# A change to a kernel

A Trainium2 kernel in Tile. Each change is traced through the code before it is run; then its result is given, and at the end why.

## The inputs

From the reference program:

~~~python
kernel_name = 'mk_xattn_seq_d1_seqx_r2_f32fa6'
~~~

The reference program's inputs, by name, type and shape:

~~~text
x: float32 [2, 2048, 640]
ctx_768: float32 [2, 128, 384]
L0_xattn_Wq: float32 [640, 640]
L0_xattn_Wk: float32 [384, 640]
L0_xattn_Wv: float32 [384, 640]
L0_xattn_Wq_ca: float32 [4, 640]
L0_xattn_Wk_ca: float32 [384, 640]
L0_xattn_Wv_ca: float32 [384, 640]
L0_xattn_Wout: float32 [640, 640]
L0_xattn_b_out: float32 [640]
~~~

## The kernel

This version passes the check below. Parts that the changes do not touch are left out, as marked.

~~~python
from contextlib import ExitStack
import concourse.bass as bass
import concourse.tile as tile
from concourse import mybir
from concourse.masks import make_identity
from concourse._compat import with_exitstack
F32 = mybir.dt.float32
AF = mybir.ActivationFunctionType
ALU = mybir.AluOpType
AX = mybir.AxisListType
P = 128
HEADS = 8
T = 4
WITHIN = "within"
class TensorInOrder:
    def __init__(self, tc):
        self.tc, self.us = tc, 0.0
    def matmul(self, out, lhsT, rhs, **kw):
        ins = self.tc.nc.tensor.matmul(out, lhsT, rhs, **kw)
        self.tc.keep_in_program_order(ins)
        n = 1
        for size in rhs.shape[1:]:
            n *= size
        if min(lhsT.shape[0], lhsT.shape[1]) <= 32:
            self.us += (n / 1.2 + 97) / 2e3
        elif min(lhsT.shape[0], lhsT.shape[1]) <= 64:
            self.us += (n / 1.2 + 54) / 1e3
        else:
            self.us += 2 * max(n / 1.2, 109) / 1e3
    def transpose(self, out, in_, ident):
        ins = self.tc.nc.tensor.transpose(out, in_, ident)
        self.tc.keep_in_program_order(ins)
        self.us += 0.109
class Fill:
    def __init__(self, done, *parts):
        self.done, self.parts, self.open, self.us = done, list(parts), False, 0.0
    def add(self, *parts):
        self.parts += parts
    def blocked(self):
        return not self.parts or any(
            not w() if callable(w) else w not in self.done
            for w in getattr(self.parts[0], "needs", ())
        )
    def step(self, pe):
        if self.blocked():
            return False
        before = pe.us
        at = next(self.parts[0], self)
        self.us += pe.us - before
        self.open = at is WITHIN
        if at is self:
            self.parts.pop(0)
        return True
class Stage:
    def __init__(self, done, what, gen, *needs):
        self.done, self.what, self.gen, self.needs = done, what, gen, needs
    def __iter__(self):
        return self
    def __next__(self):
        self.needs = ()
        try:
            return next(self.gen)
        except StopIteration:
            self.done.add(self.what)
            raise
class Slots:
    def __init__(self, done, pool, number):
        self.done, self.pool = done, pool
        self.users = [set() for _ in range(number)]
    def free(self, n):
        return lambda: sum(u <= self.done for u in self.users) >= n
    def tile(self, shape, name, users):
        at = next(i for i, u in enumerate(self.users) if u <= self.done)
        self.users[at] = set(users)
        return self.pool.tile(shape, F32, tag=f"slot{at}", name=name)
class Mix:
    def __init__(self, pe, *fills):
        self.pe, self.fills, self.at = pe, [[f, w, f.us] for f, w in fills], None
    def step(self):
        if self.at is not None and self.at.open:
            return self.at.step(self.pe)
        for f, w, us in sorted(self.fills, key=lambda x: (x[0].us - x[2]) / x[1]):
            if f.step(self.pe):
                self.at = f
                return True
        return False
    def run(self, us=None):
        while us is None or us > 0:
            before = self.pe.us
            if not self.step():
                return 0.0
            if us is not None:
                us -= self.pe.us - before
        return us
    def until(self, done, what):
        while what not in done:
            for f, _, _ in self.fills:
                if any(getattr(p, "what", None) == what for p in f.parts):
                    while self.at is not None and self.at is not f and self.at.open:
                        self.at.step(self.pe)
                    self.at = f
                    if not f.step(self.pe):
                        assert what in done or self.step(), what
                    break
            else:
                assert what in done, what
@with_exitstack
def kernel_body(
# ... lines 109 to 114 left out
    Wv: bass.AP,
    Wq_ca: bass.AP,
    Wk_ca: bass.AP,
    Wv_ca: bass.AP,
    Wout: bass.AP,
    b_out: bass.AP,
    out: bass.AP,
):
    nc = tc.nc
    pe = TensorInOrder(tc)
    B, S, H = x.shape
    NTOK, CAD = enc.shape[1], enc.shape[2]
    NK = NTOK - T
    D = H // HEADS
    NCH = H // P
    NCC = CAD // P
    NST = S // P
    NSB = S // 512
    HALF = H // 2
    SCALE = float(D) ** -0.5
    NUM, DEN = CAD - 1, S - 1
    T1 = T - 1
    Y = HEADS * T1
    D2 = 2 * D
    R = D2 - P
    G = 32
    ONE = Y + T
    const = ctx.enter_context(tc.tile_pool(name="const", bufs=1))
    xrow = ctx.enter_context(tc.tile_pool(name="xrow", bufs=3))
    xqp = ctx.enter_context(tc.tile_pool(name="xqp", bufs=1))
    hbm = ctx.enter_context(tc.tile_pool(name="hbm", bufs=2, space=bass.MemoryType.DRAM))
    done = set()
    slots = Slots(done, xqp, NSB + 1)
    ps_m = ctx.enter_context(tc.tile_pool(name="ps_m", bufs=3, space=bass.MemoryType.PSUM))
    ps_a = ctx.enter_context(tc.tile_pool(name="ps_a", bufs=1, space=bass.MemoryType.PSUM))
    matmul = pe.matmul
    transpose = pe.transpose
    ps_turns = [ps_m]
    ps_turn = [0]
    def mm_tile(name, pool=None):
        if pool is None:
            pool = ps_turns[ps_turn[0] % len(ps_turns)]
            ps_turn[0] += 1
        return pool.tile([P, 512], F32, tag="mm", name=name)
    on = ["A"]
    turn = [0]
    def evacuate(dst, src):
        turn[0] += 1
        if on[0][turn[0] % len(on[0])] == "A":
            nc.scalar.copy(dst, src)
        else:
            nc.vector.tensor_copy(dst, src)
    ident = const.tile([P, P], F32, name="ident")
    make_identity(nc, ident)
    def band(t, pattern, width, base=0):
        nc.gpsimd.memset(t, 1.0)
        nc.gpsimd.affine_select(
            out=t, in_=t, compare_op=ALU.is_ge, fill=0.0,
            base=base, pattern=pattern, channel_multiplier=1,
        )
        nc.gpsimd.affine_select(
            out=t, in_=t, compare_op=ALU.is_ge, fill=0.0,
            base=width - 1 - base, pattern=[[-a, n] for a, n in pattern], channel_multiplier=-1,
        )
    side = const.tile([P, 2], F32, name="side")
    band(side, [[-D, 2]], D)
    quarter = const.tile([P, 4], F32, name="quarter")
    band(quarter, [[-R, 4]], R)
    halves = const.tile([P, 2], F32, name="halves")
    nc.gpsimd.tensor_tensor(halves, quarter[:, :2], quarter[:, 2:], ALU.add)
    ones4 = const.tile([P, 4], F32, name="ones4")
    band(ones4, [[-G, 4]], 1, -ONE)
    ones = const.tile([P, 1], F32, name="ones")
    nc.vector.tensor_reduce(ones, ones4, AX.X, ALU.add)
    VH = 2 * R
    VR = D - VH
    side2 = const.tile([P, 2], F32, name="side2")
    band(side2, [[-VH, 2]], VH)
    eighth = const.tile([P, HEADS], F32, name="eighth")
    band(eighth, [[-VR, HEADS]], VR)
    s2f = const.tile([P, NCC, HEADS, T], F32, name="s2f")
    nc.gpsimd.memset(s2f, 0.0)
    wq_sb = const.tile([P, NCH, H], F32, name="wq_sb")
    wq4 = const.tile([P, NCH, P], F32, name="wq4")
    wout_sb = const.tile([P, NCH, H], F32, name="wout_sb")
    bias_sb = const.tile([P, H], F32, name="bias_sb")
    wyz = const.tile([P, B, 4, 2, G], F32, name="wyz")
    wyz4 = const.tile([P, B, 4, G], F32, name="wyz4")
    nc.gpsimd.memset(wyz, 0.0)
    nc.gpsimd.memset(wyz4, 0.0)
    kpad = const.tile([P, B, 3 * 4, NK], F32, name="kpad")
    vpad = [const.tile([P, HEADS, VH + 2 * VR], F32, name=f"vpad_{b}") for b in range(B)]
    y_sb = const.tile([P, NST, HEADS, G], F32, name="y_sb")
    w2_sb = const.tile([B * HEADS * T, H], F32, name="w2_sb")
    p2pad = const.tile([P, NCC, B, HEADS, T], F32, name="p2pad")
    cap = ctx.enter_context(tc.tile_pool(name="cap", bufs=1))
    small = ctx.enter_context(tc.tile_pool(name="small", bufs=3))
    sp_stack = ExitStack()
    sp = sp_stack.enter_context(tc.tile_pool(name="setup", bufs=1))
    STEPS = P * NUM // DEN + 1
    steps = sp.tile([P, NST, STEPS], F32, name="steps")
    nc.gpsimd.memset(steps, 1.0)
    first = sp.tile([P, NST], F32, name="first")
    for st in range(NST):
        q0 = st * P * NUM // DEN
        nc.vector.memset(first[:, st : st + 1], float(q0))
        nc.gpsimd.affine_select(
            out=steps[:, st], in_=steps[:, st], compare_op=ALU.is_ge, fill=0.0,
            base=NUM * P * st - DEN * (q0 + 1), pattern=[[-DEN, STEPS]], channel_multiplier=NUM,
        )
    counted = sp.tile([P, NST], F32, name="counted")
    nc.vector.tensor_reduce(counted, steps, AX.X, ALU.add)
    nc.vector.tensor_tensor(counted, counted, first, ALU.add)
    query = const.tile([P, NST], mybir.dt.uint32, name="query")
    nc.vector.tensor_copy(query, counted)
    ctx_sb = sp.tile([NTOK, B, CAD], F32, name="ctx_sb")
    nc.sync.dma_start(ctx_sb, enc.rearrange("b t c -> t b c"))
    wqca_sb = sp.tile([T, H], F32, name="wqca_sb")
    nc.sync.dma_start(wqca_sb, Wq_ca)
    def by_chunk(t):
        g = t.rearrange("p (c d) -> p c d", c=4)
        return g[:, :, :P], g[:, :, P:]
    def load_x(b, st, name):
        t = xrow.tile([P, H], F32, tag="x", name=f"{name}_{b}_{st}")
        nc.sync.dma_start(t, x[b, st * P : (st + 1) * P, :])
        return t
    def block_rows(name):
        return xrow.tile([P, 4 * H], F32, tag="xz", name=name, bufs=1)
    ca0 = const.tile([P, 2, CAD], F32, name="ca0")
    def load_ca(b):
        nc.gpsimd.memset(ca0, 0.0)
        for g in range(4):
            for u in range(2):
                row = G * g + Y
                nc.gpsimd.dma_start(ca0[row : row + T, u, :], enc[b, NK:, :])
    load_ca(0)
    def load_grouped(dst, w):
        nc.sync.dma_start(dst[:, :4, :], w.rearrange("(c r) n -> r c n", c=4)[:P])
        for g in range(4):
            nc.sync.dma_start(dst[R * g : R * (g + 1), 4, :], w[D2 * g + P : D2 * (g + 1), :])
    w_c = {}
    def load_w(name, w):
        w_c[name] = sp.tile([P, NCC, H], F32, tag="w", name=f"w_{name}", bufs=3)
        nc.sync.dma_start(w_c[name], w.rearrange("(c p) n -> p c n", p=P))
    rows_of = block_rows("xz").rearrange("p (k n) -> p k n", k=4)
    for st in range(4):
        most, rest = by_chunk(x[0, st * P : (st + 1) * P, :])
        t = rows_of[:, st]
        nc.sync.dma_start(t[:, : 4 * P].rearrange("p (c d) -> p c d", c=4), most)
        nc.sync.dma_start(t[:, 4 * P :].rearrange("p (g d) -> p g d", g=4), rest)
        if st == 2:
            load_grouped(wq_sb, Wq)
    load_w("kca", Wk_ca)
    load_w("k", Wk)
    def columns(t, last):
        nc.vector.tensor_copy(
            last.rearrange("p n (g d) -> p n g d", g=4),
            t.rearrange("p n (g d) -> p n g d", g=4)[:, :, :, P:],
        )
        return lambda i, c: t[:, i, D2 * c : D2 * c + P] if c < 4 else last[:, i, :]
    ctxT = sp.tile([P, NCC, B, NTOK], F32, name="ctxT")
    caT = sp.tile([P, NCC, B * T], F32, name="caT")
    wqcaT = sp.tile([P, NCH, T], F32, name="wqcaT")
    def setup_first():
        for cc in range(NCC):
            pt = mm_tile(f"pt_ctx_{cc}")
            for b in range(B):
                transpose(
                    pt[:, b * NTOK : (b + 1) * NTOK], ctx_sb[:, b, cc * P : (cc + 1) * P], ident
                )
            evacuate(ctxT[:, cc, :, :].rearrange("p b t -> p (b t)"), pt[:, : B * NTOK])
        nc.vector.tensor_copy(
            caT.rearrange("p c (b t) -> p c b t", b=B), ctxT[:, :, :, NK:]
        )
        pw = mm_tile("pt_wqca")
        rest = sp.tile([T, P], F32, name="wqca_rest")
        nc.vector.tensor_copy(rest.rearrange("p (g d) -> p g d", g=4), by_chunk(wqca_sb)[1])
        for c in range(NCH):
            src = wqca_sb[:, D2 * c : D2 * c + P] if c < 4 else rest
            transpose(pw[:, c * T : (c + 1) * T], src, ident[:T, :T])
        nc.vector.tensor_copy(wqcaT.rearrange("p c t -> p (c t)"), pw[:, : NCH * T])
        spread_yz(wqcaT.rearrange("p (c x) t -> p c x t", x=1).to_broadcast([P, NCH, B, T]), Y)
    def spread_yz(w, k0):
        k1 = k0 + w.shape[3]
        for b in range(B):
            for j in range(2):
                nc.vector.tensor_scalar(
                    wyz[:, b, :, j, k0:k1], w[:, :4, b, :], side[:, j : j + 1], None, ALU.mult
                )
                nc.vector.tensor_scalar(
                    wyz4[:, b, 2 * j + 1, k0:k1], w[:, 4, b, :], halves[:, j : j + 1], None,
                    ALU.mult,
                )
    wq_of = columns(wq_sb, wq4)
    def setup_a2():
        mask = sp.tile([P, NCH, HEADS], F32, tag="mask", name="mask")
# ... lines 311 to 314 left out
        kca_of = columns(w_c["kca"], sp.tile([P, NCC, P], F32, tag="w4", name="kca4"))
        p2 = mm_tile("p2_kca")
# ... lines 317 to 327 left out
        flat = sp.tile([P, NCH, B, T], F32, name="flat_kca")
        nc.vector.tensor_copy(flat.rearrange("p c b t -> p (c b t)"), p2[:, : NCH * B * T])
        diff = sp.tile([P, NCH, B, T1], F32, name="diff_kca")
# ... lines 331 to 333 left out
        blk = sp.tile([P, NCH, B, HEADS, T1], F32, tag="blk", name="blk_kca")
# ... lines 335 to 342 left out
        for i in range(NCH):
            wqT = sp.tile([P, NCH, P], F32, tag="wqT", name=f"wqT_{i}", bufs=2)
# ... lines 345 to 366 left out
    def setup_keys():
        load_w("v", Wv)
        k_of = columns(w_c["k"], sp.tile([P, NCC, P], F32, tag="w4", name="k4"))
        for c in range(NCH):
# ... lines 371 to 380 left out
            for i in range(2 if c < 4 else 4):
                of = side[:, i : i + 1] if c < 4 else quarter[:, i : i + 1]
                nc.vector.tensor_scalar(kpad[:, :, 2 * c + i, :], pk3, of, None, ALU.mult)
            yield
    def setup_values():
        by_head = Wout.rearrange("(c j d) n -> j d c n", c=4, j=2)
        for j in range(2):
            nc.sync.dma_start(wout_sb[VH * j : VH * (j + 1), :4, :], by_head[j, :VH])
        for h in range(HEADS):
            nc.sync.dma_start(
                wout_sb[VR * h : VR * (h + 1), 4, :], Wout[D * h + VH : D * (h + 1), :]
            )
        nc.sync.dma_start(bias_sb, b_out[None, :].to_broadcast([P, H]))
        vca = sp.tile([B * T, NCH * P], F32, name="vca")
        def spread(dst, src, u):
            s4 = src.rearrange("p (h d) -> p h d", h=4)
            d4 = dst[:, 4 * u : 4 * u + 4, :]
            evacuate(d4[:, :, :VH], s4[:, :, :VH])
            for j in range(2):
                evacuate(
                    d4.rearrange("p (g j) d -> p g j d", j=2)[
                        :, :, j, VH + VR * j : VH + VR * (j + 1)
                    ],
                    s4.rearrange("p (g j) d -> p g j d", j=2)[:, :, j, VH:],
                )
        for u in range(2):
            pv = mm_tile(f"pvca_{u}")
            for cc in range(NCC):
                matmul(
                    pv[: B * T, :HALF],
                    caT[:, cc, :],
                    w_c["vca"][:, cc, u * HALF : (u + 1) * HALF],
                    start=(cc == 0),
                    stop=(cc == NCC - 1),
                )
            s4 = pv[: B * T, :HALF].rearrange("p (h d) -> p h d", h=4)
            evacuate(
                vca[:, : 4 * P].rearrange("p (h d) -> p h d", d=VH)[:, 4 * u : 4 * u + 4],
                s4[:, :, :VH],
            )
            evacuate(
# ... lines 422 to 425 left out
        pt = mm_tile("pt_vca")
# ... lines 427 to 431 left out
        vcaT = sp.tile([P, NCH, B, T], F32, name="vcaT")
        evacuate(vcaT.rearrange("p c b t -> p (c b t)"), pt[:, : NCH * B * T])
        mask = sp.tile([P, NCH, HEADS], F32, tag="mask", name="mask_v")
# ... lines 435 to 438 left out
        blk = sp.tile([P, NCH, B, HEADS, T], F32, tag="blk", name="blk_vca")
        for b in range(B):
            nc.vector.tensor_tensor(
                blk[:, :, b, :, :],
                vcaT[:, :, b, :].unsqueeze(2).to_broadcast([P, NCH, HEADS, T]),
                mask.unsqueeze(3).to_broadcast([P, NCH, HEADS, T]),
                ALU.mult,
            )
        yield
        for b in range(B):
            nc.gpsimd.memset(vpad[b], 0.0)
            for u in range(2):
                pv = mm_tile(f"pv_{b}_{u}")
                for cc in range(NCC):
                    matmul(
                        pv[:, :HALF],
                        ctxT[:, cc, b, :],
                        w_c["v"][:, cc, u * HALF : (u + 1) * HALF],
                        start=(cc == 0),
                        stop=(cc == NCC - 1),
                    )
                spread(vpad[b][:NK], pv[:NK, :HALF], u)
                yield
        for u in range(2):
            pw = mm_tile(f"pw2_{u}")
            for c in range(NCH):
                matmul(
                    pw[: B * HEADS * T, :HALF],
                    blk[:, c, :, :, :].rearrange("p b h t -> p (b h t)"),
                    wout_sb[:, c, u * HALF : (u + 1) * HALF],
                    start=(c == 0), stop=(c == NCH - 1),
                )
            evacuate(w2_sb[:, u * HALF : (u + 1) * HALF], pw[: B * HEADS * T, :HALF])
            yield
    late = ExitStack()
    pools = {}
    def open_late():
        for name, bufs in (("ea", 2), ("prod", 1), ("e", 2), ("ht", 5), ("eb", 1), ("pT", 1)):
            pools[name] = late.enter_context(tc.tile_pool(name=f"p_{name}", bufs=bufs))
    xt = {}
    blocks = [(b, sb) for b in range(B) for sb in range(NSB)]
    yz_of, o2_of, q_of, e_of, pT_of, early_of = {}, {}, {}, {}, {}, {}
    def x_tile(b, sb, again):
        users = [] if again else [("yz", b, sb)]
        users += [("q", b, sb)] if again or b == 0 else []
        t = slots.tile([P, 4, NCH, P], f"xt_{b}_{sb}", users)
        for kind in ("q",) if again else ("q", "yz") if b == 0 else ("yz",):
            xt[kind, b, sb] = t
        return t
    def x_first():
        t = x_tile(0, 0, False)
        flat = t.rearrange("p k c s -> p (k c s)")
        for n in range(4 * NCH):
            k, c = divmod(n, NCH)
            if n % 4 == 0:
                pt = mm_tile(f"pt_x_{n // 4}")
            transpose(
                pt[:, n % 4 * P : (n % 4 + 1) * P], rows_of[:, k, c * P : (c + 1) * P], ident
            )
            if n % 4 == 3:
                evacuate(flat[:, (n - 3) * P : (n + 1) * P], pt)
    def x_block(b, sb, again=False):
        t = x_tile(b, sb, again)
        xi = block_rows(f"xi_{b}_{sb}")
        most = xi[:, : 4 * 4 * P].rearrange("p (c r a) -> p c r a", c=4, a=R)
        rest = xi[:, 4 * 4 * P :].rearrange("p (r a) -> p r a", a=R)
        v = x[b, 512 * sb : 512 * (sb + 1), :].rearrange("(r s) (c d) -> s c r d", s=R, c=4)
        for i in range(4):
            rows = slice(R * i, R * (i + 1))
            nc.sync.dma_start(most[rows], v[:, :, :, R * i : R * (i + 1)])
            nc.sync.dma_start(rest[rows], v[:, i, :, P:])
        for k in range(4):
            nc.vector.transpose(
                t[:, k, :4], most[:, :, 4 * k : 4 * (k + 1)].rearrange("p c r a -> p c (r a)")
            )
        nc.vector.transpose(t[:, :, 4], rest.rearrange("p (k r) a -> p k (r a)", k=4))
        yield
    def yz_block(b, sb):
        t = xt["yz", b, sb]
        yz = yz_of[b, sb] = cap.tile([P, 2, 512], F32, tag="yz", name=f"yz_{b}_{sb}", bufs=NSB + 1)
# ... lines 519 to 543 left out
    def maxima(b, sq, mx, sb, gap):
        yz = yz_of[b, sb]
        for ct in range(NCC):
            for u in range(2):
                q4 = sq.tile([P, 4, 512], F32, tag="sq", name=f"s1_{b}_{sb}_{ct}_{u}")
# ... lines 549 to 560 left out
    def less_maxima(b, mx):
        mt = pools["ea"].tile([P, NCC, 2, P], F32, tag="ea", name=f"mt_{b}")
        nc.gpsimd.memset(mt, 0.0)
        mt_cols = mt.rearrange("p a j (g k) -> p (a j) g k", k=32)[:, :, :, ONE]
        nc.vector.tensor_reduce(mt_cols, mx.rearrange("p a j g s -> p (a j) g s"), AX.X, ALU.max)
        yield 1.0
        for j in range(2):
            pm = mm_tile(f"pm_{b}_{j}")
            for ct in range(NCC):
                transpose(pm[:, ct * P : (ct + 1) * P], mt[:, ct, j, :], ident)
            nc.vector.tensor_tensor(ca0[:, j, :], ca0[:, j, :], pm[:, :CAD], ALU.subtract)
        yield 1.0
    def contraction(b, sq, gap):
        prod = pools["prod"].tile([P, NCC, 2, 4, Y], F32, tag="prod", name=f"prod_{b}")
        for j in range(2):
            acc = mm_tile(f"acc_{b}_{j}", ps_a)
            def contract(st, e):
                for g in range(4):
                    matmul(
                        acc[32 * g : 32 * (g + 1), :CAD],
                        y_sb[:, st, 4 * j + g, :],
                        e[:, g, :],
                        start=(st == 0),
                        stop=(st == NST - 1),
                    )
            last = None
            for st in range(NST):
                q4 = sq.tile([P, 4, 512], F32, tag="sq", name=f"s2_{b}_{j}_{st}")
# ... lines 589 to 596 left out
                e = pools["ea"].tile([P, 4, CAD], F32, tag="ea", name=f"ea_{b}_{j}_{st}")
# ... lines 598 to 603 left out
            accs = pools["ea"].tile([P, 4, CAD], F32, tag="ea", name=f"accs_{b}_{j}")[:, 0, :]
# ... lines 605 to 607 left out
            for ct in range(NCC):
                transpose(pt[:, ct * P : (ct + 1) * P], accs[:, ct * P : (ct + 1) * P], ident)
            p4 = pt[:, :CAD].rearrange("p (a g k) -> p a g k", a=NCC, g=4)
            r = small.tile([P, NCC, 4], F32, tag="r1", name=f"r1_{b}_{j}")
            nc.vector.reciprocal(r, p4[:, :, :, ONE])
            nc.vector.tensor_tensor(
                prod[:, :, j, :, :], p4[:, :, :, :Y],
                r.unsqueeze(3).to_broadcast([P, NCC, 4, Y]), ALU.mult,
            )
            yield 0.0
        if b + 1 < B:
            load_ca(b + 1)
        for ct in range(NCC):
            nc.vector.tensor_reduce(
                s2f[:, ct, :, 1:],
                prod[:, ct, :, :, :].rearrange("p j g (h t) -> p h t (j g)", t=T1),
                AX.X, ALU.add,
            )
        N = NCC * HEADS
        s2 = s2f.rearrange("p a h t -> p (a h) t")
        m2 = small.tile([P, N], F32, tag="m2", name=f"m2_{b}", bufs=1)
        nc.vector.tensor_reduce(m2, s2, AX.X, ALU.max)
        p2 = small.tile([P, N, T], F32, tag="p2", name=f"p2_{b}", bufs=1)
        nc.vector.tensor_tensor(p2, s2, m2.unsqueeze(2).to_broadcast([P, N, T]), ALU.subtract)
        nc.scalar.activation(p2, p2, AF.Exp, scale=SCALE)
        r2 = small.tile([P, N], F32, tag="r2", name=f"r2_{b}", bufs=1)
        nc.vector.tensor_reduce(r2, p2, AX.X, ALU.add)
        nc.vector.reciprocal(r2, r2)
        nc.gpsimd.memset(p2pad, 0.0)
        nc.vector.tensor_tensor(
            p2pad[:, :, b], p2.rearrange("p (a h) t -> p a h t", a=NCC),
            r2.rearrange("p (a h) -> p a h", a=NCC).unsqueeze(3).to_broadcast([P, NCC, HEADS, T]),
            ALU.mult,
        )
        pt = mm_tile(f"pt_p2_{b}")
        yield 3.0
        for ct in range(NCC):
            transpose(
                pt[: B * HEADS * T, ct * P : (ct + 1) * P],
                p2pad[:, ct].rearrange("p b h t -> p (b h t)"), ident,
            )
        p2T = pools["ea"].tile([P, 4, CAD], F32, tag="ea", name=f"p2T_{b}")[: B * HEADS * T, 0, :]
        nc.scalar.copy(p2T, pt[: B * HEADS * T, :CAD])
        yield 1.5
        o2_of[b] = hbm.tile([CAD, H], F32, tag=f"o2_{b}", name=f"o2_{b}", bufs=1)
        for ct in range(NCC):
            o2 = xrow.tile([P, H], F32, tag="x", name=f"o2_{b}_{ct}")
            for u in range(2):
                cols = slice(u * HALF, (u + 1) * HALF)
                po = mm_tile(f"po2_{b}_{ct}_{u}")
                matmul(
                    po[:, :HALF], p2T[:, ct * P : (ct + 1) * P], w2_sb[:, cols],
                    start=True, stop=True,
                )
                nc.vector.tensor_tensor(o2[:, cols], po[:, :HALF], bias_sb[:, cols], ALU.add)
            nc.sync.dma_start(o2_of[b][ct * P : (ct + 1) * P, :], o2)
            yield 1.5
        done.add(("o2", b))
    def room(n):
        q_of[n] = slots.tile([P, NCH, 512], f"q_{n}", [("s", 2 * n), ("s", 2 * n + 1)])
        yield from ()
    def queries(n, chunks):
        t = xt["q", *blocks[n]]
        if n not in q_of:
            yield from room(n)
        for c in chunks:
            pq = mm_tile(f"pq_{n}_{c}")
            for i in range(NCH):
                matmul(
                    pq, wq_of(i, c), t[:, :, i, :],
                    start=(i == 0), stop=(i == NCH - 1),
                )
                if i < NCH - 1:
                    yield WITHIN
            evacuate(q_of[n][:, c, :], pq)
            yield
    def tiles(m):
        b, m = divmod(m, NST // 2)
        return [(b, 2 * m + k) for k in range(2)]
    def scores(m):
        q = q_of[m // 2]
        for b, st in tiles(m):
            rows = slice(st % 4 * P, (st % 4 + 1) * P)
            e = pools["e"].tile([P, HEADS, NTOK], F32, tag="e", name=f"p_{b}_{st}")
            for u in range(2):
                sc = mm_tile(f"sc_{b}_{st}_{u}")
                for i, c in enumerate((2 * u, 2 * u + 1, 4)):
                    to = sc[:, : 4 * NK].rearrange("p (i j k) -> p i j k", i=2, j=2)
                    n0 = 2 * c if c < 4 else 2 * (4 + u)
                    matmul(
                        to[:, i, :, :] if c < 4 else to[:, :, 1, :],
                        q[:, c, rows],
                        kpad[:, b, n0 : n0 + 2, :],
                        start=(i == 0),
                        stop=(i == 2),
                        skip_group_check=True,
                    )
                s4 = sc[:, : 4 * NK].rearrange("p (h k) -> p h k", k=NK)
                m = small.tile([P, 4], F32, tag="m", name=f"m_{b}_{st}_{u}")
                nc.vector.tensor_reduce(m, s4, AX.X, ALU.max)
                nc.vector.tensor_tensor(
                    e[:, 4 * u : 4 * u + 4, :NK], s4,
                    m.unsqueeze(2).to_broadcast([P, 4, NK]), ALU.subtract,
                )
                if u == 0:
                    yield
            et = e[:, :, :NK]
            nc.scalar.activation(et, et, AF.Exp, scale=SCALE)
            nc.gpsimd.memset(e[:, :, NK:], 0.0)
            r = small.tile([P, HEADS], F32, tag="r", name=f"r_{b}_{st}")
            nc.vector.tensor_reduce(r, et, AX.X, ALU.add)
            nc.vector.reciprocal(r, r)
            nc.gpsimd.tensor_tensor(et, et, r.unsqueeze(2).to_broadcast([P, HEADS, NK]), ALU.mult)
            e_of[b, st] = e
            yield
    def turned(m):
        eb = pools["eb"].tile([P, 4, 2, HEADS, R], F32, tag="eb", name=f"eb_{m}")
        for k, at in enumerate(tiles(m)):
            nc.vector.transpose(eb[:, :, k], e_of.pop(at).rearrange("p h (j b) -> p j h b", j=4))
        kept = hbm.tile([P, 4, 2 * HEADS * R], F32, tag="hbm", name=f"kept_{m}")
        nc.sync.dma_start(kept, eb.rearrange("p j k h a -> p j (k h a)"))
        pT = pT_of[m] = pools["pT"].tile([P, 4, 2, HEADS, R], F32, tag="pT", name=f"pT_{m}")
        by_keys = kept.rearrange("(i b) j n -> j b i n", i=4)
        for j in range(4):
            nc.sync.dma_start(
                pT[R * j : R * (j + 1)].rearrange("p i k h a -> p i (k h a)"), by_keys[j]
            )
        yield
    def values(m):
        N = 2 * P
        b = tiles(m)[0][0]
        xr = [load_x(b, tiles(m)[0][1], "xo")]
        pT = pT_of.pop(m)
        hsT = []
        for c0, n in ((0, 2), (2, 2), (4, 1)):
            ph = mm_tile(f"ph_{m}_{c0}")
            for k in range(n):
                for h in (2 * (c0 + k), 2 * (c0 + k) + 1) if c0 < 4 else ():
                    half = slice(VH * (h % 2), VH * (h % 2 + 1))
                    matmul(
                        ph[half, k * N : (k + 1) * N], vpad[b][:, h, :VH], pT[:, :, :, h, :].rearrange("p i k a -> p k i a"),
                        start=True, stop=True, skip_group_check=True,
                    )
            for h in (0, 2, 4, 6, 1, 3, 5, 7) if c0 == 4 else ():
                quarter = slice(R * (h // 2), R * (h // 2 + 1))
                matmul(
                    ph[quarter, :N], vpad[b][:, h, VH:], pT[:, :, :, h, :].rearrange("p i k a -> p k i a"),
                    start=(h % 2 == 0), stop=(h % 2 == 1), skip_group_check=True,
                )
            t = pools["ht"].tile([P, n * N], F32, tag=f"ht{n}", name=f"hsT_{m}_{c0}", bufs=2)
            evacuate(t, ph[:, : n * N])
            hsT += [t[:, k * N : (k + 1) * N] for k in range(n)]
            yield
        for k, (b, st) in enumerate(tiles(m)):
            rows = slice(k * P, (k + 1) * P)
            if k == 0:
                xr.append(load_x(b, st + 1, "xo"))
            whole = ("o2", b) in done
            if whole:
                add_second(xr[k], b, st)
            for u in range(2):
                cols = slice(u * HALF, (u + 1) * HALF)
                po = mm_tile(f"po_{b}_{st}_{u}")
                for c in range(NCH):
                    matmul(
                        po[:, :HALF], hsT[c][:, rows], wout_sb[:, c, cols],
                        start=(c == 0), stop=(c == NCH - 1),
                    )
                    if c == 2:
                        yield WITHIN
                nc.vector.tensor_tensor(xr[k][:, cols], xr[k][:, cols], po[:, :HALF], ALU.add)
                yield
            if ("o2", b) in done:
                if not whole:
                    add_second(xr[k], b, st)
                nc.sync.dma_start(out[b, st * P : (st + 1) * P, :], xr[k])
            else:
                early_of[b, st] = hbm.tile([P, H], F32, tag="early", name=f"early_{b}_{st}", bufs=8)
                nc.sync.dma_start(early_of[b, st], xr[k])
    def add_second(t, b, st):
        nc.gpsimd.indirect_dma_start(
            out=t, out_offset=None, in_=o2_of[b],
            in_offset=bass.IndirectOffsetOnAxis(ap=query[:, st : st + 1], axis=0),
            compute_op=ALU.add,
        )
    def completed(b, st):
        t = xrow.tile([P, H], F32, tag="x", name=f"xe_{b}_{st}")
        nc.sync.dma_start(t, early_of.pop((b, st)))
        add_second(t, b, st)
        nc.sync.dma_start(out[b, st * P : (st + 1) * P, :], t)
        yield
    def stage(what, gen, *needs):
        return Stage(done, what, gen, *needs)
    def pair(first, second):
        live = [first, second]
        while live:
            for g in list(live):
                at = WITHIN
                while at is WITHIN:
                    at = next(g, live)
                    if at is live:
                        live.remove(g)
                    else:
                        yield at
    def chain(*parts):
        for p in parts:
            yield from p
    def weave(main, fill):
        due = 0.0
        for gap in main:
            due = fill.run(due + gap)
    mx_of = {}
    sq_stack = ExitStack()
    sq = sq_stack.enter_context(tc.tile_pool(name="ps_sq", bufs=1, space=bass.MemoryType.PSUM))
    units = B * NST // 2
    def begin(b):
        mx_of[b] = small.tile([P, NCC, 2, 4, NSB], F32, tag="mx", name=f"mx_{b}", bufs=1)
    def ahead(m):
        parts, needs = [], []
        if m + 1 < units:
            parts.append(turned(m + 1))
        if m + 2 < units:
            parts.append(stage(("s", m + 2), scores(m + 2)))
        n = m // 2 + 2
        if NSB <= n < len(blocks):
            if m % 2 == 0:
                parts.insert(0, room(n))
                parts.append(queries(n, (0, 1, 2)))
                needs += [("again", *blocks[n]), slots.free(1)]
            else:
                parts.append(stage(("q", *blocks[n]), queries(n, (3, 4))))
        return stage(("t", m), pair(chain(*parts), values(m)), *needs)
    setup_first()
    begin(0)
    x_first()
    def adapter_stages(kind, b, sb, *needs):
        gen = x_block(b, sb) if kind == "x" else yz_block(b, sb)
        return stage((kind, b, sb), gen, *needs)
    def early(n):
        needs = [("x", *blocks[n])] if n else []
        return stage(("q", *blocks[n]), queries(n, range(NCH)), slots.free(1), *needs)
    own = Fill(
        done,
        adapter_stages("x", 0, 1),
        stage("keys", setup_keys()),
        adapter_stages("yz", 0, 1, ("half", 0, 0)),
        adapter_stages("x", 0, 2),
        stage("values", setup_values()),
        adapter_stages("yz", 0, 2, ("half", 0, 1)),
        adapter_stages("x", 0, 3),
        adapter_stages("yz", 0, 3, ("half", 0, 2)),
    )
    text = Fill(done, *[early(n) for n in range(NSB)])
    Mix(pe, (text, 1)).run(5.0)
    fill = Mix(pe, (own, 1), (text, 1))
    weave(setup_a2(), fill)
    own.parts.insert(0, adapter_stages("yz", 0, 0))
    for sb in range(NSB):
        fill.until(done, ("yz", 0, sb))
        weave(maxima(0, sq, mx_of[0], sb, 3.0), fill)
    fill.until(done, "values")
    sp_stack.close()
    open_late()
    text.add(
        stage(("s", 0), scores(0)), stage("turned", turned(0)), stage(("s", 1), scores(1)),
        *[ahead(m) for m in range(units)],
    )
    weave(less_maxima(0, mx_of[0]), fill)
    ps_turns[:] = [ps_m]
    on[0] = "D"
    own.add(adapter_stages("x", 1, 0, slots.free(1), ("q", *blocks[NSB - 1])))
    weave(contraction(0, sq, 2.0), fill)
    begin(1)
    on[0] = "A"
    ps_turns[:] = [ps_m, ps_m, ps_m, ps_a]
    own.add(adapter_stages("yz", 1, 0), *[stage("early", completed(*at)) for at in early_of])
    for sb in range(1, NSB):
        own.add(
            adapter_stages("x", 1, sb, slots.free(1)),
            adapter_stages("yz", 1, sb, ("half", 1, sb - 1)),
        )
    again = Fill(done, *[stage(("again", 1, sb), x_block(1, sb, True), slots.free(2)) for sb in range(NSB)])
    fill = Mix(pe, (own, 1), (text, 1), (again, 1))
    for sb in range(NSB):
        fill.until(done, ("yz", 1, sb))
        weave(maxima(1, sq, mx_of[1], sb, 4.8), fill)
    weave(less_maxima(1, mx_of[1]), fill)
    ps_turns[:] = [ps_m]
    on[0] = "AD"
    weave(contraction(1, sq, 2.0), fill)
    own.add(*[stage("early", completed(*at)) for at in early_of])
    sq_stack.close()
    ps_rest = ctx.enter_context(tc.tile_pool(name="ps_r", bufs=4, space=bass.MemoryType.PSUM))
# ... lines 901 to 904 left out
_INS = [
# ... lines 906 to 908 left out
_OUTS = [((2, 2048, 640), "float32")]
def kernel(**inputs):
# ... lines 911 to 917 left out
    for name in _INS:
        a = _np.ascontiguousarray(inputs[name])
        arrays[f"in_{name}_dram"] = a
        args.append(nc.dram_tensor(f"in_{name}_dram", a.shape, _mybir.dt.from_np(a.dtype), kind="ExternalInput").ap())
    for i, (shape, dtype) in enumerate(_OUTS):
        dt = _mybir.dt.from_np(_np.dtype(dtype))
        args.append(nc.dram_tensor(f"out_{i}_dram", shape, dt, kind="ExternalOutput").ap())
# ... lines 925 to 930 left out
~~~

## The check

Each version is built for the chip and then run in the instruction-level simulator with its race detector on. The run must end, and the outputs must be finite and agree with the reference within bounds. A version can fail by a data race, a semaphore race, a deadlock, NaN or inf, wrong values, a read of memory that it has not written, or a refusal by the build. The simulator fills memory that was never written with NaN and refuses most reads of bytes that still belong to an earlier tile. Tile gives a tile its slot at its first write; tiles of one tag take their slots in the order in which the code first writes them, while other ready work may be reordered; a deadlock over slots is found when the kernel is built. The race detector takes semaphore waits and drains, with what follows from them, as order. Queue order serves between TensorE's matmuls and transposes, except in the row-tile case below; on another engine it does not order a compute instruction's write after an earlier compute instruction's read, whatever the distance. It also counts as data races, when nothing orders them, two engines on one PSUM bank and 32-partition quadrant, reads included; two matmuls from different row tiles of one tiling mode into one bank and quadrant; and two Pool instructions in which different Q7 cores both read or both write the same 16 partitions, the cores being counted from each operand's start partition. A wait on an engine's compute instruction covers its earlier compute instructions. Most reads of SBUF or PSUM bytes last written under another tensor's name are refused, padding included.

## Change 1, to the kernel above

~~~diff
--- before.py
+++ after.py
@@ -140,13 +140,15 @@
     G = 32
     ONE = Y + T
     const = ctx.enter_context(tc.tile_pool(name="const", bufs=1))
-    xrow = ctx.enter_context(tc.tile_pool(name="xrow", bufs=3))
+    xrow = ctx.enter_context(tc.tile_pool(name="xrow", bufs=4))
     xqp = ctx.enter_context(tc.tile_pool(name="xqp", bufs=1))
     hbm = ctx.enter_context(tc.tile_pool(name="hbm", bufs=2, space=bass.MemoryType.DRAM))
     done = set()
     slots = Slots(done, xqp, NSB + 1)
     ps_m = ctx.enter_context(tc.tile_pool(name="ps_m", bufs=3, space=bass.MemoryType.PSUM))
     ps_a = ctx.enter_context(tc.tile_pool(name="ps_a", bufs=1, space=bass.MemoryType.PSUM))
+    def dma(out, in_):
+        tc.keep_in_program_order(nc.sync.dma_start(out, in_))
     matmul = pe.matmul
     transpose = pe.transpose
     ps_turns = [ps_m]
@@ -197,7 +199,6 @@
     wq_sb = const.tile([P, NCH, H], F32, name="wq_sb")
     wq4 = const.tile([P, NCH, P], F32, name="wq4")
     wout_sb = const.tile([P, NCH, H], F32, name="wout_sb")
-    bias_sb = const.tile([P, H], F32, name="bias_sb")
     wyz = const.tile([P, B, 4, 2, G], F32, name="wyz")
     wyz4 = const.tile([P, B, 4, G], F32, name="wyz4")
     nc.gpsimd.memset(wyz, 0.0)
@@ -205,8 +206,9 @@
     kpad = const.tile([P, B, 3 * 4, NK], F32, name="kpad")
     vpad = [const.tile([P, HEADS, VH + 2 * VR], F32, name=f"vpad_{b}") for b in range(B)]
     y_sb = const.tile([P, NST, HEADS, G], F32, name="y_sb")
-    w2_sb = const.tile([B * HEADS * T, H], F32, name="w2_sb")
-    p2pad = const.tile([P, NCC, B, HEADS, T], F32, name="p2pad")
+    N2 = B * HEADS * T
+    w2_sb = const.tile([N2 + 1, H], F32, name="w2_sb")
+    p2pad = const.tile([P, NCC, N2 + 1], F32, name="p2pad")
     cap = ctx.enter_context(tc.tile_pool(name="cap", bufs=1))
     small = ctx.enter_context(tc.tile_pool(name="small", bufs=3))
     sp_stack = ExitStack()
@@ -228,15 +230,15 @@
     query = const.tile([P, NST], mybir.dt.uint32, name="query")
     nc.vector.tensor_copy(query, counted)
     ctx_sb = sp.tile([NTOK, B, CAD], F32, name="ctx_sb")
-    nc.sync.dma_start(ctx_sb, enc.rearrange("b t c -> t b c"))
+    dma(ctx_sb, enc.rearrange("b t c -> t b c"))
     wqca_sb = sp.tile([T, H], F32, name="wqca_sb")
-    nc.sync.dma_start(wqca_sb, Wq_ca)
+    dma(wqca_sb, Wq_ca)
     def by_chunk(t):
         g = t.rearrange("p (c d) -> p c d", c=4)
         return g[:, :, :P], g[:, :, P:]
     def load_x(b, st, name):
         t = xrow.tile([P, H], F32, tag="x", name=f"{name}_{b}_{st}")
-        nc.sync.dma_start(t, x[b, st * P : (st + 1) * P, :])
+        dma(t, x[b, st * P : (st + 1) * P, :])
         return t
     def block_rows(name):
         return xrow.tile([P, 4 * H], F32, tag="xz", name=name, bufs=1)
@@ -249,19 +251,19 @@
                 nc.gpsimd.dma_start(ca0[row : row + T, u, :], enc[b, NK:, :])
     load_ca(0)
     def load_grouped(dst, w):
-        nc.sync.dma_start(dst[:, :4, :], w.rearrange("(c r) n -> r c n", c=4)[:P])
+        dma(dst[:, :4, :], w.rearrange("(c r) n -> r c n", c=4)[:P])
         for g in range(4):
-            nc.sync.dma_start(dst[R * g : R * (g + 1), 4, :], w[D2 * g + P : D2 * (g + 1), :])
+            dma(dst[R * g : R * (g + 1), 4, :], w[D2 * g + P : D2 * (g + 1), :])
     w_c = {}
     def load_w(name, w):
         w_c[name] = sp.tile([P, NCC, H], F32, tag="w", name=f"w_{name}", bufs=3)
-        nc.sync.dma_start(w_c[name], w.rearrange("(c p) n -> p c n", p=P))
+        dma(w_c[name], w.rearrange("(c p) n -> p c n", p=P))
     rows_of = block_rows("xz").rearrange("p (k n) -> p k n", k=4)
     for st in range(4):
         most, rest = by_chunk(x[0, st * P : (st + 1) * P, :])
         t = rows_of[:, st]
-        nc.sync.dma_start(t[:, : 4 * P].rearrange("p (c d) -> p c d", c=4), most)
-        nc.sync.dma_start(t[:, 4 * P :].rearrange("p (g d) -> p g d", g=4), rest)
+        dma(t[:, : 4 * P].rearrange("p (c d) -> p c d", c=4), most)
+        dma(t[:, 4 * P :].rearrange("p (g d) -> p g d", g=4), rest)
         if st == 2:
             load_grouped(wq_sb, Wq)
     load_w("kca", Wk_ca)
@@ -385,12 +387,12 @@
     def setup_values():
         by_head = Wout.rearrange("(c j d) n -> j d c n", c=4, j=2)
         for j in range(2):
-            nc.sync.dma_start(wout_sb[VH * j : VH * (j + 1), :4, :], by_head[j, :VH])
+            dma(wout_sb[VH * j : VH * (j + 1), :4, :], by_head[j, :VH])
         for h in range(HEADS):
-            nc.sync.dma_start(
+            dma(
                 wout_sb[VR * h : VR * (h + 1), 4, :], Wout[D * h + VH : D * (h + 1), :]
             )
-        nc.sync.dma_start(bias_sb, b_out[None, :].to_broadcast([P, H]))
+        dma(w2_sb[N2:, :], b_out[None, :])
         vca = sp.tile([B * T, NCH * P], F32, name="vca")
         def spread(dst, src, u):
             s4 = src.rearrange("p (h d) -> p h d", h=4)
@@ -463,12 +465,12 @@
             pw = mm_tile(f"pw2_{u}")
             for c in range(NCH):
                 matmul(
-                    pw[: B * HEADS * T, :HALF],
+                    pw[:N2, :HALF],
                     blk[:, c, :, :, :].rearrange("p b h t -> p (b h t)"),
                     wout_sb[:, c, u * HALF : (u + 1) * HALF],
                     start=(c == 0), stop=(c == NCH - 1),
                 )
-            evacuate(w2_sb[:, u * HALF : (u + 1) * HALF], pw[: B * HEADS * T, :HALF])
+            evacuate(w2_sb[:N2, u * HALF : (u + 1) * HALF], pw[:N2, :HALF])
             yield
     late = ExitStack()
     pools = {}
@@ -477,7 +479,8 @@
             pools[name] = late.enter_context(tc.tile_pool(name=f"p_{name}", bufs=bufs))
     xt = {}
     blocks = [(b, sb) for b in range(B) for sb in range(NSB)]
-    yz_of, o2_of, q_of, e_of, pT_of, early_of = {}, {}, {}, {}, {}, {}
+    yz_of, o2_of, q_of, e_of, pT_of, xr_of, early_of = {}, {}, {}, {}, {}, {}, {}
+    whole = set()
     def x_tile(b, sb, again):
         users = [] if again else [("yz", b, sb)]
         users += [("q", b, sb)] if again or b == 0 else []
@@ -505,8 +508,8 @@
         v = x[b, 512 * sb : 512 * (sb + 1), :].rearrange("(r s) (c d) -> s c r d", s=R, c=4)
         for i in range(4):
             rows = slice(R * i, R * (i + 1))
-            nc.sync.dma_start(most[rows], v[:, :, :, R * i : R * (i + 1)])
-            nc.sync.dma_start(rest[rows], v[:, i, :, P:])
+            dma(most[rows], v[:, :, :, R * i : R * (i + 1)])
+            dma(rest[rows], v[:, i, :, P:])
         for k in range(4):
             nc.vector.transpose(
                 t[:, k, :4], most[:, :, 4 * k : 4 * (k + 1)].rearrange("p c r a -> p c (r a)")
@@ -634,8 +637,10 @@
         nc.vector.tensor_reduce(r2, p2, AX.X, ALU.add)
         nc.vector.reciprocal(r2, r2)
         nc.gpsimd.memset(p2pad, 0.0)
+        nc.gpsimd.memset(p2pad[:, :, N2:], 1.0)
+        n2 = b * HEADS * T
         nc.vector.tensor_tensor(
-            p2pad[:, :, b], p2.rearrange("p (a h) t -> p a h t", a=NCC),
+            p2pad[:, :, n2 : n2 + HEADS * T].rearrange("p a (h t) -> p a h t", t=T), p2.rearrange("p (a h) t -> p a h t", a=NCC),
             r2.rearrange("p (a h) -> p a h", a=NCC).unsqueeze(3).to_broadcast([P, NCC, HEADS, T]),
             ALU.mult,
         )
@@ -643,15 +648,15 @@
         yield 3.0
         for ct in range(NCC):
             transpose(
-                pt[: B * HEADS * T, ct * P : (ct + 1) * P],
-                p2pad[:, ct].rearrange("p b h t -> p (b h t)"), ident,
-            )
-        p2T = pools["ea"].tile([P, 4, CAD], F32, tag="ea", name=f"p2T_{b}")[: B * HEADS * T, 0, :]
-        nc.scalar.copy(p2T, pt[: B * HEADS * T, :CAD])
+                pt[: N2 + 1, ct * P : (ct + 1) * P], p2pad[:, ct], ident,
+            )
+        p2T = pools["ea"].tile([P, 4, CAD], F32, tag="ea", name=f"p2T_{b}")[: N2 + 1, 0, :]
+        nc.scalar.copy(p2T, pt[: N2 + 1, :CAD])
         yield 1.5
         o2_of[b] = hbm.tile([CAD, H], F32, tag=f"o2_{b}", name=f"o2_{b}", bufs=1)
         for ct in range(NCC):
-            o2 = xrow.tile([P, H], F32, tag="x", name=f"o2_{b}_{ct}")
+            o2 = pools["ea"].tile([P, 4, CAD], F32, tag="ea", name=f"o2_{b}_{ct}")
+            o2 = o2.rearrange("p g k -> p (g k)")[:, :H]
             for u in range(2):
                 cols = slice(u * HALF, (u + 1) * HALF)
                 po = mm_tile(f"po2_{b}_{ct}_{u}")
@@ -659,8 +664,8 @@
                     po[:, :HALF], p2T[:, ct * P : (ct + 1) * P], w2_sb[:, cols],
                     start=True, stop=True,
                 )
-                nc.vector.tensor_tensor(o2[:, cols], po[:, :HALF], bias_sb[:, cols], ALU.add)
-            nc.sync.dma_start(o2_of[b][ct * P : (ct + 1) * P, :], o2)
+                evacuate(o2[:, cols], po[:, :HALF])
+            dma(o2_of[b][ct * P : (ct + 1) * P, :], o2)
             yield 1.5
         done.add(("o2", b))
     def room(n):
@@ -725,18 +730,27 @@
         for k, at in enumerate(tiles(m)):
             nc.vector.transpose(eb[:, :, k], e_of.pop(at).rearrange("p h (j b) -> p j h b", j=4))
         kept = hbm.tile([P, 4, 2 * HEADS * R], F32, tag="hbm", name=f"kept_{m}")
-        nc.sync.dma_start(kept, eb.rearrange("p j k h a -> p j (k h a)"))
+        dma(kept, eb.rearrange("p j k h a -> p j (k h a)"))
+        for _ in range(3):
+            yield
         pT = pT_of[m] = pools["pT"].tile([P, 4, 2, HEADS, R], F32, tag="pT", name=f"pT_{m}")
         by_keys = kept.rearrange("(i b) j n -> j b i n", i=4)
         for j in range(4):
-            nc.sync.dma_start(
-                pT[R * j : R * (j + 1)].rearrange("p i k h a -> p i (k h a)"), by_keys[j]
-            )
+            dma(pT[R * j : R * (j + 1)].rearrange("p i k h a -> p i (k h a)"), by_keys[j])
+        yield
+    def residual(m):
+        xr_of[m] = [load_x(b, st, "xo") for b, st in tiles(m)]
+        yield
+        yield
+        if ("o2", tiles(m)[0][0]) in done:
+            for t, at in zip(xr_of[m], tiles(m)):
+                add_second(t, *at)
+            whole.add(m)
         yield
     def values(m):
         N = 2 * P
         b = tiles(m)[0][0]
-        xr = [load_x(b, tiles(m)[0][1], "xo")]
+        xr = xr_of.pop(m)
         pT = pT_of.pop(m)
         hsT = []
         for c0, n in ((0, 2), (2, 2), (4, 1)):
@@ -760,11 +774,6 @@
             yield
         for k, (b, st) in enumerate(tiles(m)):
             rows = slice(k * P, (k + 1) * P)
-            if k == 0:
-                xr.append(load_x(b, st + 1, "xo"))
-            whole = ("o2", b) in done
-            if whole:
-                add_second(xr[k], b, st)
             for u in range(2):
                 cols = slice(u * HALF, (u + 1) * HALF)
                 po = mm_tile(f"po_{b}_{st}_{u}")
@@ -778,12 +787,12 @@
                 nc.vector.tensor_tensor(xr[k][:, cols], xr[k][:, cols], po[:, :HALF], ALU.add)
                 yield
             if ("o2", b) in done:
-                if not whole:
+                if m not in whole:
                     add_second(xr[k], b, st)
-                nc.sync.dma_start(out[b, st * P : (st + 1) * P, :], xr[k])
+                dma(out[b, st * P : (st + 1) * P, :], xr[k])
             else:
                 early_of[b, st] = hbm.tile([P, H], F32, tag="early", name=f"early_{b}_{st}", bufs=8)
-                nc.sync.dma_start(early_of[b, st], xr[k])
+                dma(early_of[b, st], xr[k])
     def add_second(t, b, st):
         nc.gpsimd.indirect_dma_start(
             out=t, out_offset=None, in_=o2_of[b],
@@ -791,15 +800,16 @@
             compute_op=ALU.add,
         )
     def completed(b, st):
-        t = xrow.tile([P, H], F32, tag="x", name=f"xe_{b}_{st}")
-        nc.sync.dma_start(t, early_of.pop((b, st)))
+        t = pools["ea"].tile([P, 4, CAD], F32, tag="ea", name=f"xe_{b}_{st}")
+        t = t.rearrange("p g k -> p (g k)")[:, :H]
+        dma(t, early_of.pop((b, st)))
         add_second(t, b, st)
-        nc.sync.dma_start(out[b, st * P : (st + 1) * P, :], t)
+        dma(out[b, st * P : (st + 1) * P, :], t)
         yield
     def stage(what, gen, *needs):
         return Stage(done, what, gen, *needs)
-    def pair(first, second):
-        live = [first, second]
+    def together(*live):
+        live = list(live)
         while live:
             for g in list(live):
                 at = WITHIN
@@ -823,9 +833,9 @@
     def begin(b):
         mx_of[b] = small.tile([P, NCC, 2, 4, NSB], F32, tag="mx", name=f"mx_{b}", bufs=1)
     def ahead(m):
-        parts, needs = [], []
+        parts, needs, more = [], [], []
         if m + 1 < units:
-            parts.append(turned(m + 1))
+            more = [turned(m + 1), residual(m + 1)]
         if m + 2 < units:
             parts.append(stage(("s", m + 2), scores(m + 2)))
         n = m // 2 + 2
@@ -836,7 +846,7 @@
                 needs += [("again", *blocks[n]), slots.free(1)]
             else:
                 parts.append(stage(("q", *blocks[n]), queries(n, (3, 4))))
-        return stage(("t", m), pair(chain(*parts), values(m)), *needs)
+        return stage(("t", m), together(*more, chain(*parts), values(m)), *needs)
     setup_first()
     begin(0)
     x_first()
@@ -869,7 +879,8 @@
     sp_stack.close()
     open_late()
     text.add(
-        stage(("s", 0), scores(0)), stage("turned", turned(0)), stage(("s", 1), scores(1)),
+        stage(("s", 0), scores(0)), stage("turned", together(turned(0), residual(0))),
+        stage(("s", 1), scores(1)),
         *[ahead(m) for m in range(units)],
     )
     weave(less_maxima(0, mx_of[0]), fill)
~~~

### Trace

1. Hunks in order.
- `xrow` goes from 3 to 4 buffers. A helper `dma` chains SP DMAs with `keep_in_program_order`.
- `bias_sb` goes away. `w2_sb` becomes `[N2 + 1, H]` and `p2pad` becomes `[P, NCC, N2 + 1]`, with N2 = 64.
- Printed SP loads and stores use `dma`. The bias is loaded into `w2_sb[N2:, :]`, and the evacuation writes `w2_sb[:N2]`.
- `p2pad` gets a column of ones. The transposes give 65 rows, and `o2` moves from tag `x` to tag `ea`.
- `turned` gets three yields before its `pT` loads. `residual` takes over the `x` loads and the early `add_second`. `xe` moves to `ea`.
- `pair` becomes `together`. `ahead` runs `turned` and `residual` beside the chain instead of inside it.

2. Shapes. H = 640 and D = 80, so D2 = 160, R = 32 and NCH = 5. S = 2048 gives NST = 16, NSB = 4 and units = 16. `w2_sb[64:65]` starts at partition 64 and is written by DMA, which may start there. The other rows are written by `evacuate(w2_sb[:N2, ...])` in two halves. All 65 rows are therefore written under the name `w2_sb` before `po2` reads them.

3. Does the ones column survive? Pool sets `p2pad` to 0.0 and then sets `p2pad[:, :, 64:]` to 1.0. Both start at partition 0, so each Q7 core writes its own 16 partitions. VectorE then writes columns n2 to n2+31, which are 0–31 for b=0 and 32–63 for b=1. Column 64 stays 1. The transpose of `[128, 65]` fills `pt[:65, ...]` for each ct, and the copy reads exactly `pt[:65, :CAD]`. The product is p2·w2 + 1·bias, the same as the removed addition. For b=0 the other batch's rows multiply zero by finite values. The contraction over 65 rows fits the 128-row array, and the output of 320 fp32 fits one bank.

4. Engine of the new evacuation. In contraction 0 `on[0]` is "D", and in contraction 1 it is "AD". Both engines may read PSUM and write SBUF. `o2` is cut from a `[P, 4*CAD]` tile at 640 columns. CAD is a multiple of 128, and two chunks already give 1024. A single chunk would give 512, but then `o2[:, cols]` would not fit; the input list gives CAD = 384. The accumulator use `acc[..., :CAD]` bounds it at 512.

5. Tag `ea` has 2 buffers. At the end of a contraction, `p2T` lives across all ct. `o2_b_0` is written and stored by `dma` before `o2_b_1` begins. At most two tiles are live in program order, and the waiting `o2_b_1` depends only on an earlier store. This closes.

6. Can `xe` meet two live `ea` tiles inside a contraction, and block SP ahead of loads that the matmuls need? The first batch is placed in `own` before `x(1,1)` and `yz(1,1)`. `fill.until(done, ("yz", 1, 1))` empties it before `maxima(1, ..., 1)`. The printed lines of `maxima` take tiles from `sq`, and `ea` was not open for b=0. The second batch is added after contraction 1. Neither batch overlaps a contraction.

7. Tag `x`. In `together` for m, `xr(m)` holds two tiles and `residual(m+1)` loads two more, which makes four. The loads for m+2 come in the next stage, after the final DMAs of m in SP order. `o2` and `xe` have left this tag. Four buffers suffice.

8. `pT` has 1 buffer, and SP is now ordered. Would the loads of `pT(m+1)` block SP before values(m) has read `pT(m)`?
- Round 1: `turned` stores `kept` and yields, then values does c0=0.
- Round 2: second yield, then c0=2.
- Round 3: third yield, then c0=4.
- Round 4: the `pT(m+1)` loads.

All matmuls reading `pT(m)` are earlier in the program. The reader of the older `kept` is also earlier. For m=0, four rounds of `together(turned(0), residual(0))` finish before `("s", 1)`. For m=15 `more` is empty, and values pops entries made by stage 14.

9. `e` tiles have 2 buffers. Round 1 pops and transposes both `e_of` tiles of m+1 before the chain starts scores(m+2).

10. `room(n)` used to run in the stage's first step, together with the check `slots.free(1)`. Now `turned` and `residual` each take a step before it. Can `own` or `again` take the slot in between? Both steps issue no TensorE work, so `pe.us` and each fill's `us` stay equal and `Mix.run` does not exit. The sort order is unchanged. Any fill sorted before text was out of parts or blocked on `done` or `slots`, and none of that changes in these steps. `until` tries `own` first, which is equally still blocked. `room` therefore gets its slot.

11. Does each output get its second part exactly once? If `o2` is done at residual's third step, `whole` holds m and the end of values skips the addition. If it becomes done later, `if m not in whole` adds. If it is not done by the store, the tile goes to `early_of` and `completed` adds it. A unit that straddles gives one tile by each of the last two routes, each counted once.

12. `early` has `bufs=8` in the DRAM pool `hbm`, and its stores and reads are now in one SP order. For b=0, stage m=4 needs `("again", 1, 0)`, and that fill is made after contraction 0. So only m=0..3 finish, which is exactly 8 tiles. For b=1 the count is set by pace. Units 4–11 cost about 14 us of values, 5 us of scores and half of 21 us of queries, near 30 us each. For a ninth live tile, more than four b=1 units would have to finish before contraction 1 ends. The `gap` yields in `maxima` and `contraction` are left out, so this cannot be completed. Moderate widths put it at two to four units.

13. Space. `xrow` gains 2560 bytes, `bias_sb` gives back 2560, and `p2pad` gains a few bytes per chunk plus padding. Growth is tens of bytes.

14. In-order setup loads. `load_w("v")` may wait for a `w` slot read in `setup_a2`, which is partly left out. In `own`, the stage after `keys` is blocked on `("half", 0, 0)`, so no later printed load is needed by that reader.

15. Weighing. No printed line gives a certain fault. The riskiest accesses are the `pT` loads in SP order, closed by `for _ in range(3): yield`. The forecast is a pass, with deadlock as the main alternative.

Verdict before the run: it passes the check (chance of passing: 74 in 100).

### Result

The version passed the check.

## Why change 1 passed

A near version deadlocked:

~~~text
DeadlockException: Deadlock detected!
Tile xe_0_0_1941 (needed by I-1942, InstDMACopy from kernel.py::151) is waiting for a slot of tag 'x' of pool 'xrow' (bufs=4); all of that tag's slots are held by xo_0_6_1634, xo_0_7_1636, xo_0_8_1909, xo_0_9_1911.
If the tiles on a line above must be live at the same time, raise bufs= for their tag or give some of them another tag.
  line 935, in kernel: with _tile.TileContext(nc) as tc:
~~~

From that version to this one:

~~~diff
--- before.py
+++ after.py
@@ -801,5 +801,6 @@
         )
     def completed(b, st):
-        t = xrow.tile([P, H], F32, tag="x", name=f"xe_{b}_{st}")
+        t = pools["ea"].tile([P, 4, CAD], F32, tag="ea", name=f"xe_{b}_{st}")
+        t = t.rearrange("p g k -> p (g k)")[:, :H]
         dma(t, early_of.pop((b, st)))
         add_second(t, b, st)
~~~

The place most likely to break is tag "x" of `xrow`, now with `bufs=4`. `residual(m + 1)` runs beside `values(m)`, so in mid-stage two tiles of unit m and two of unit m+1 are live. That fills all four slots. A unit's slots are freed only after its closing `dma(...)`, and `keep_in_program_order` fixes that DMA's place among the chained `dma` calls.

The near version took `xe` from this tag. Its message lists `xo_0_6`, `xo_0_7` (unit 3) and `xo_0_8`, `xo_0_9` (unit 4) as holders while `xe_0_0` waits. The closing store of unit 3 likely stands behind the waiting load in that order, so the slot never comes free. The message names the holders, not that edge.

In the passing version, `completed` takes `pools["ea"].tile(...)`. The first batch stands in `own` before `("x", 1, 1)`, so `fill.until(done, ("yz", 1, 1))` empties it during the second batch element's maxima phase. The second is added after contraction 1. Successive `xe` tiles share the two "ea" slots, and each waits only for uses of that tag that come earlier in the program: the contraction's last reads and stores, then earlier `xe` stores. The rule about the full tag comes from the message; the live counts come from the code.

On a chip. No chip run of this version is shown, and a pass in the simulator leaves that open.

The trace in hindsight. The forecast was right. Step 7 decided it, with "`o2` and `xe` have left this tag. Four buffers suffice"; step 6 covered the new home of `xe`. Step 12 is false in "only m=0..3 finish, which is exactly 8 tiles". Eight is an upper bound. The near version's message shows both tiles of unit 3 still held when `xe_0_0` asks for a slot, so likely at most six tiles had gone to `early`. Step 12's b=1 count rested on left-out `gap` yields and assumed widths. The pass does not give the count. Step 14 left `load_w("v")` partly open, and the pass settles that. Step 6 also leaned on unprinted lines of `maxima`.

To carry over. When DMAs are chained in program order and tiles are loaded a unit ahead, count every user of the tag that can be issued in mid-stage, fills such as `completed` included, against `bufs`, and check that each waiting load needs only releases that come earlier in the chain.
